# A change to a kernel

A Trainium2 kernel in Tile. Each change is traced through the code before it is run; then its result is given, and at the end why.

## The inputs

From the reference program:

~~~python
kernel_name = 'mk_flamingo_gated_d4_seqx_r4_1f1cdb'
~~~

The reference program's inputs, by name, type and shape:

~~~text
x: float32 [1, 2048, 256]
ctx_1024: float32 [1, 1601, 256]
mask_BxS2_if0: int32 [1, 1601]
mask_BxSxS2_bf0: bool [1, 2048, 1601]
mask_BxS2_bf0: bool [1, 1601]
g_xattn: float32 [4]
g_ffn: float32 [4]
L0_xattn_Wk: float32 [256, 256]
L0_xattn_bk: float32 [256]
L0_xattn_Wv: float32 [256, 256]
L0_xattn_bv: float32 [256]
L0_xattn_Wq: float32 [256, 256]
L0_xattn_bq: float32 [256]
L0_xattn_Woff: float32 [80, 256]
L0_xattn_boff: float32 [80]
L0_xattn_Wo: float32 [256, 256]
L0_xattn_bo: float32 [256]
L0_ffn_w1: float32 [1024, 256]
L0_ffn_conv_w: float32 [1024, 1, 3]
L0_ffn_conv_b: float32 [1024]
L0_ffn_w2: float32 [256, 1024]
L1_xattn_Wq: float32 [256, 256]
L1_xattn_bq: float32 [256]
L1_xattn_Wk: float32 [256, 256]
L1_xattn_bk: float32 [256]
L1_xattn_Wv: float32 [256, 256]
L1_xattn_bv: float32 [256]
L1_xattn_Wo: float32 [256, 256]
L1_xattn_bo: float32 [256]
L1_ffn_w_gate: float32 [1024, 256]
L1_ffn_w_up: float32 [1024, 256]
L1_ffn_w_down: float32 [256, 1024]
L2_xattn_Wq: float32 [256, 256]
L2_xattn_Wk: float32 [256, 256]
L2_xattn_Wv: float32 [256, 256]
L2_xattn_Wo: float32 [256, 256]
L2_ffn_shared_w1: float32 [1024, 256]
L2_ffn_shared_b1: float32 [1024]
L2_ffn_shared_w2: float32 [256, 1024]
L2_ffn_shared_b2: float32 [256]
L2_ffn_router_w: float32 [8, 256]
L2_ffn_router_b: float32 [8]
L2_ffn_spec_w1: float32 [8, 1024, 256]
L2_ffn_spec_b1: float32 [8, 1024]
L2_ffn_spec_w2: float32 [8, 256, 1024]
L2_ffn_spec_b2: float32 [8, 256]
L3_xattn_Wq: float32 [256, 256]
L3_xattn_Wkv: float32 [256, 512]
L3_xattn_Wout: float32 [256, 256]
L3_xattn_bout: float32 [256]
L3_ffn_router_w: float32 [8, 256]
L3_ffn_w1: float32 [8, 1024, 256]
L3_ffn_b1: float32 [8, 1024]
L3_ffn_w2: float32 [8, 256, 1024]
L3_ffn_b2: float32 [8, 256]
~~~

## The kernel

This version passes the check below. Parts that the changes do not touch are left out, as marked.

~~~python
from contextlib import ExitStack
import concourse.bass as bass
import concourse.tile as tile
from concourse import mybir
from concourse.masks import make_causal_mask, make_identity
from concourse._compat import with_exitstack
F32 = mybir.dt.float32
F32R = mybir.dt.float32r
F16 = mybir.dt.float16
BF16 = mybir.dt.bfloat16
I32 = mybir.dt.int32
U32 = mybir.dt.uint32
# ... lines 13 to 15 left out
AX = mybir.AxisListType
P = 128
S = 2048
S2 = 1601
D = 256
H = 16
HD = 16
NK = 5
HK = H * NK
FF = 1024
NE = 8
NC = S // P
EPS = 1e-5
NEG = -1e30
MAGIC = 12582912.0
VW = 17
VT = 4 * VW + 16
SW = (S2 + 3) // 4
TROWS = S2 + 3
# ... lines 35 to 40 stand in the diff
    const = ctx.enter_context(tc.tile_pool(name="const", bufs=1))
    res = ctx.enter_context(tc.tile_pool(name="res", bufs=1))
    sm = ctx.enter_context(tc.tile_pool(name="sm", bufs=2))
    psum = ctx.enter_context(tc.tile_pool(name="psum", bufs=2, space=bass.MemoryType.PSUM))
    dram = ctx.enter_context(tc.tile_pool(name="dram", bufs=1, space=bass.MemoryType.DRAM))
    def ps_two(name):
        return psum.tile([P, 2, 512], F32, tag="mx", name=name)
    def ps_st(name):
        return psum.tile([P, 512], F32, tag="st", name=name)
    def ps_acc(name):
        return psum.tile([P, 512], F32, tag="ac", name=name, bufs=1)
    def ps_one(name):
        return psum.tile([P, 512], F32, tag="ms", name=name, bufs=1)
    def row(pool, ap, n, name, tag=None):
        t = pool.tile([P, n], ap.dtype, tag=tag or name, name=name)
        nc.sync.dma_start(t, ap.partition_broadcast(P))
        return t
    def load(pool, ap, name, tag=None, bufs=None):
        t = pool.tile(list(ap.shape), ap.dtype, tag=tag or name, name=name, bufs=bufs)
        nc.sync.dma_start(t, ap)
        return t
    x = res.tile([P, NC, D], F32, tag="x", name="x")
    for c in range(NC - 1, -1, -4):
# ... lines 64 to 67 left out
    diag = const.tile([P, 3 * P], F32, tag="diag", name="diag")
    nc.gpsimd.memset(diag, 0.0)
    nc.gpsimd.affine_select(
        out=diag, in_=diag, compare_op=ALU.not_equal, fill=1.0, base=P - 1,
        pattern=[[-1, 3 * P]], channel_multiplier=1,
    )
    ident = diag[:, P - 1 : 2 * P - 1]
    down1 = diag[:, P - 2 : 2 * P - 2]
    down1_in = diag[:, 2 * P - 2 : 3 * P - 2]
    up1 = diag[:, P : 2 * P]
    up1_in = diag[0:1, 0:P]
    ident_b = const.tile([P, P], BF16, tag="ident_b", name="ident_b")
    nc.vector.tensor_copy(ident_b, ident)
    cmask = const.tile([P, P], BF16, tag="cmask", name="cmask")
    make_causal_mask(nc, cmask, mask_val=NEG)
    cmaskT = const.tile([P, P], BF16, tag="cmaskT", name="cmaskT")
    nc.gpsimd.memset(cmaskT, 0.0)
    nc.gpsimd.affine_select(
# ... lines 86 to 91 stand in the diff
    nc.scalar.activation(gates, gates, AF.Tanh)
    def gate_x(i):
        return gates[:, i : i + 1]
    def gate_f(i):
        return gates[:, 4 + i : 5 + i]
    def add_gated(pool, c, o, gate, bias=None):
        if bias is not None:
            t = pool.tile([P, D], F32, tag="og", name=f"og_{c}", bufs=1)
            nc.vector.tensor_tensor(t, o, bias, ALU.add)
            o = t
        nc.vector.scalar_tensor_tensor(x[:, c, :], o, gate, x[:, c, :], ALU.mult, ALU.add)
    def rsqrt(out_, v, n, name):
        y = sm.tile([P, n], F32, tag=f"rsy{n}", name=f"rsy_{name}")
        t = sm.tile([P, n], F32, tag=f"rst{n}", name=f"rst_{name}")
        yi = y.bitcast(I32)
        nc.vector.tensor_scalar(yi, v.bitcast(I32), 1, None, ALU.logical_shift_right)
        nc.vector.tensor_scalar(yi, yi, -1.0, float(0x5F3759DF), ALU.mult, ALU.add)
        for k in range(3):
            nc.vector.scalar_tensor_tensor(t, y, -0.5, y, ALU.mult, ALU.mult)
            nc.vector.tensor_tensor(t, t, v, ALU.mult)
# ... lines 112 to 118 stand in the diff
            nc.vector.bn_stats(st, x[:, c0 + i, :])
            nc.vector.bn_aggr(mv[:, i, :], st)
        v = sm.tile([P, n], F32, tag=f"va{n}", name=f"va_{name}")
# ... lines 122 to 128 stand in the diff
                ALU.subtract, ALU.mult,
            )
        return xn
    def turned(xT, xn, n, name):
        for dd in range(2):
            pt = ps_one(f"lnT_{name}_{dd}")
            for i in range(n):
                nc.tensor.transpose(
                    pt[:, i * P : (i + 1) * P], xn[:, i, dd * P : (dd + 1) * P], ident
                )
            nc.scalar.copy(xT[:, dd, : n * P], pt[:, : n * P])
    def quantised(outs, ins, pool, name, width):
        n = len(ins)
        am = sm.tile([P, n, 2], F32, tag=f"am{n}", name=f"am_{name}")
        for i, t in enumerate(ins):
            nc.vector.tensor_reduce(
                am[:, i, 0:1], t, AX.X, ALU.max, apply_absolute_value=True
# ... lines 146 to 150 left out
        for i, (t, o) in enumerate(zip(ins, outs)):
            nc.vector.tensor_scalar(t, t, am[:, i, 1:2], MAGIC, ALU.mult, ALU.add)
            nc.vector.tensor_scalar(o, t, MAGIC, None, ALU.subtract)
        return am[:, :, 0]
    def ternary(out_, w, name, ones):
        ws = const.tile([P, 2], F32, tag=f"ws_{name}", name=f"ws_{name}")
        w = w.rearrange("p c n -> p (c n)")
        nc.vector.tensor_reduce(ws[:, 1:2], w, AX.X, ALU.add, apply_absolute_value=True)
        pt = ps_one(f"wsum_{name}")
        nc.tensor.matmul(pt[:, 0:1], ones, ws[:, 1:2], start=True, stop=True)
        nc.vector.tensor_scalar(
            ws[:, 0:1], pt[:, 0:1], 1.0 / (D * FF), 1e-5, ALU.mult, ALU.max
# ... lines 163 to 165 left out
        nc.vector.tensor_scalar(w, w, MAGIC, 1.0, ALU.subtract, ALU.min)
        nc.vector.tensor_scalar(
            out_.rearrange("p c n -> p (c n)"), w, -1.0, None, ALU.max
        )
        return ws[:, 0:1]
    def power(out_, m, e, name):
        o = out_.bitcast(I32)
        nc.vector.tensor_scalar(out_[:, 0:1], m, 1e-30, None, ALU.max)
        nc.vector.tensor_scalar(o[:, 0:1], o[:, 0:1], 0x7F800000, None, ALU.bitwise_and)
        nc.vector.tensor_scalar(
            o[:, 0:1], o[:, 0:1], -1.0, float((254 + e) << 23), ALU.mult, ALU.add
        )
        nc.vector.tensor_scalar(
            o[:, 1:2], o[:, 0:1], -1.0, float(254 << 23), ALU.mult, ALU.add
        )
    kd = {
        li: dram.tile([H, 64, K2 + (S if li == 3 else 0)], F32, tag=f"kd{li}", name=f"kd{li}")
        for li in (1, 2, 3)
    }
    md = dram.tile([S, K2], BF16, tag="md", name="md")
    w1d = dram.tile([P, 12, FF], F16, tag="w1d", name="w1d")
    w2d = dram.tile([P, 8, D], BF16, tag="w2d", name="w2d")
    wgd = dram.tile([P, 4, FF], BF16, tag="wgd", name="wgd")
    wdd = dram.tile([P, 8, D], BF16, tag="wdd", name="wdd")
    vd = {
        li: dram.tile(
            [4, P, NCK + (NC if li == 3 else 0), VT], F32, tag=f"vd{li}", name=f"vd{li}"
        )
        for li in (1, 2, 3)
    }
    blocks = [(t0, 512) for t0 in range(S - 512, -1, -512)]
    def aux_rows(pool):
        t = pool.tile([P, 8], F32, tag="auxc", name="auxc")
        ti = pool.tile([P, 2], I32, tag="auxi", name="auxi")
        nc.gpsimd.iota(ti[:, 0:1], pattern=[[0, 1]], base=0, channel_multiplier=1)
        nc.vector.tensor_scalar(ti[:, 1:2], ti[:, 0:1], 15, None, ALU.bitwise_and)
        nc.vector.tensor_scalar(ti[:, 0:1], ti[:, 0:1], 47, None, ALU.bitwise_and)
        nc.vector.tensor_copy(t[:, 0:2], ti)
        one, pad, tmp = t[:, 2:3], t[:, 3:4], t[:, 4:5]
        nc.vector.tensor_scalar(pad, t[:, 1:2], float(PADROW), None, ALU.is_equal)
        nc.vector.tensor_scalar(one, t[:, 0:1], 2.5, None, ALU.is_lt)
        lo = 32 + AUXB
        nc.vector.tensor_scalar(tmp, t[:, 0:1], lo - 0.5, None, ALU.is_gt)
        nc.vector.tensor_tensor(one, one, tmp, ALU.add)
        nc.vector.tensor_scalar(tmp, t[:, 0:1], lo + 2.5, None, ALU.is_gt)
        nc.vector.tensor_tensor(one, one, tmp, ALU.subtract)
        return one, pad
    def keys(pool, li, w, bias, src, s0, n_all, at, last=0):
        for ee in range(2):
            hi = pool.tile([P, n_all + last], F32R, tag="khi", name=f"khi{li}_{ee}_{at}")
            lo = pool.tile([P, n_all + last], F32R, tag="klo", name=f"klo{li}_{ee}_{at}")
            for n0 in range(0, n_all, 512):
                n = min(512, n_all - n0)
                pk = ps_st(f"pk{li}_{ee}_{at + n0}")
                for dd in range(2):
                    nc.tensor.matmul(
                        pk[:, :n], w[:, dd, ee * P : (ee + 1) * P],
                        src[:, dd, s0 + n0 : s0 + n0 + n], start=dd == 0, stop=dd == 1,
                    )
                h = hi[:, n0 : n0 + n]
                if bias is None:
                    nc.scalar.copy(h, pk[:, :n])
                    nc.vector.tensor_tensor(
                        lo[:, n0 : n0 + n], pk[:, :n], h.bitcast(F32), ALU.subtract
                    )
                else:
                    b = bias[:, ee : ee + 1]
                    nc.scalar.activation(h, pk[:, :n], AF.Identity, bias=b)
                    nc.vector.scalar_tensor_tensor(
                        lo[:, n0 : n0 + n], pk[:, :n], b, h.bitcast(F32), ALU.add, ALU.subtract
                    )
            for t in (hi, lo) if last else ():
                nc.vector.tensor_copy(
                    t[:, n_all:], t[:, n_all - 1 : n_all].bitcast(F32).to_broadcast([P, last])
# ... lines 240 to 245 left out
    def value_tiles(pool):
        ts = []
        for i in range(3):
# ... lines 249 to 253 left out
            ts.append(t)
        return ts
    def values(ts, li, w, bias, src, s0, n_all, ci0):
        for i in range((n_all + P - 1) // P):
            kp = min(P, n_all - i * P)
            pv = ps_st(f"pv{li}_{ci0 + i}")
            for dd in range(2):
                nc.tensor.matmul(
                    pv[:kp, :D], src[:, dd, s0 + i * P : s0 + i * P + kp], w[:, dd, :],
# ... lines 263 to 267 left out
            if bias is not None:
                nc.vector.tensor_tensor(
                    o4, i4, bias[:kp].rearrange("p (g j d) -> p g j d", g=4, d=HD), ALU.add
# ... lines 271 to 274 left out
    table = dram.tile([H * TROWS, 64], F32, tag="table", name="table")
    def gather_table(pool, cT):
        wk = load(pool, a["L0_wk"], "wk0", tag="wk")
        wv = load(pool, a["L0_wv"], "wv0", tag="wv")
        bk = row(pool, a["L0_bk"], D, "bk0")
        bv = row(pool, a["L0_bv"], D, "bv0")
# ... lines 281 to 287 left out
        for kc in range(NCK):
# ... lines 289 to 291 left out
            pt = ps_st(f"pkv_{kc}")
            for i, (w, bias) in enumerate(((wk, bk), (wv, bv))):
                for dd in range(2):
                    nc.tensor.matmul(
                        pt[:kp, i * D : (i + 1) * D], cT[:, dd, k0 : k0 + kp], w[:, dd, :],
                        start=dd == 0, stop=dd == 1,
                    )
                nc.vector.tensor_tensor(
                    kv[:kp, :, i * HD : (i + 1) * HD],
                    pt[:kp, i * D : (i + 1) * D].rearrange("p (h d) -> p h d", d=HD),
                    bias[:kp].rearrange("p (h d) -> p h d", d=HD),
# ... lines 303 to 306 left out
    def sampled_setup(s0, pool):
        w = {
            "wq": load(s0, a["L0_wq"], "wq0"),
            "woff": load(s0, a["L0_woff"], "woff0"),
            "wo": load(s0, a["L0_wo"], "wo0"),
            "bqp": load(s0, a["L0_bqp"], "bqp0"),
            "bq4": row(s0, a["L0_bq"], D, "bq0"),
            "boff": row(s0, a["L0_boff"], HK, "boff0"),
            "bo": row(s0, a["L0_bo"], D, "bo0"),
        }
        nc.vector.tensor_scalar(w["bq4"], w["bq4"], 0.25, None, ALU.mult)
        mi = pool.tile([P, S2], I32, tag="mi", name="mi")
# ... lines 319 to 321 left out
        ln = s0.tile([P, 4], F32, tag="ln", name="ln")
        L, rL, nL, nan = (ln[:, i : i + 1] for i in range(4))
        nc.vector.tensor_reduce(L, mf, AX.X, ALU.add)
        nc.vector.tensor_scalar(L, L, 1.0, None, ALU.subtract)
# ... lines 326 to 329 left out
        def counted(n, pattern, base, cm, name):
            ti = pool.tile([P, n], I32, tag="ti", name=f"{name}_i")
            view = ti if len(pattern) == 1 else ti.rearrange("p (h k) -> p h k", k=NK)
            nc.gpsimd.iota(view, pattern=pattern, base=base, channel_multiplier=cm)
            t = s0.tile([P, n], F32, tag=name, name=name)
            nc.vector.tensor_copy(t, ti)
# ... lines 336 to 344 left out
    def sampled_in(s2, w, c):
        xn = normed(s2, c, 1, f"s{c}")
        xT = s2.tile([P, 2, P], F32, tag="xT0", bufs=1, name=f"xT0_{c}")
        pt = ps_one(f"xT0p_{c}")
        for dd in range(2):
# ... lines 350 to 361 left out
        for dd in range(2):
# ... lines 363 to 365 left out
        for ee in range(2):
            nc.scalar.activation(
                qT[:, ee, :], pq[:, ee * P : (ee + 1) * P], AF.Identity,
                bias=w["bqp"][:, ee : ee + 1],
# ... lines 370 to 372 left out
        po = ps_one(f"poff_{c}")
# ... lines 374 to 383 left out
        f0 = s2.tile([P, HK], F32, tag="f0", name=f"f0_{c}", bufs=1)
        f1 = s2.tile([P, HK], F32, tag="f1", name=f"f1_{c}", bufs=1)
        L, rL, nL = w["L"], w["rL"], w["nL"]
# ... lines 387 to 406 left out
        for u in range(NU):
            g = s2.tile([P, ku, 64], F32, tag="g", name=f"g_{c}_{u}", bufs=NU + 1)
            for k in range(ku):
                nc.gpsimd.indirect_dma_start(
                    out=g[:, k, :], out_offset=None, in_=table[:, :],
                    in_offset=bass.IndirectOffsetOnAxis(
# ... lines 413 to 418 left out
    def sampled_out(s2, w, c, q4, ww, gs):
# ... lines 420 to 433 left out
        s1 = sm.tile([P, H, NK], F32, tag="s1", name=f"s1_{c}", bufs=2)
# ... lines 435 to 463 left out
        pt = ps_one(f"cxT_{c}")
        for dd in range(2):
# ... lines 466 to 470 left out
        po = ps_one(f"po0_{c}")
        for dd in range(2):
# ... lines 473 to 476 left out
    def conv_setup(f0, pool, ones):
        w1 = load(pool, a["L0_w1"], "L0w1", tag="fw", bufs=1)
        s1 = ternary(w1, w1, "l0w1", ones)
# ... lines 480 to 502 left out
        w2 = load(pool, a["L0_w2"], "L0w2", tag="fw", bufs=1)
# ... lines 504 to 508 left out
        cb = row(f0, a["conv_b"], FF, "cb")
# ... lines 510 to 523 left out
    def conv_in(fp, w, c):
        xn = normed(fp, c, 1, f"c{c}")
# ... lines 526 to 528 left out
        pt = ps_one(f"xqT_{c}")
        for dd in range(2):
# ... lines 531 to 534 left out
        p2 = pt[:, :D].rearrange("p (d n) -> p d n", d=2)
# ... lines 536 to 544 left out
    def conv_chunk(fp, w, c, w1c, w2q):
        sx = w["sx"]
        pt = ps_one(f"cs_{c}")
# ... lines 548 to 564 left out
        for t in range(3):
            ph = ps_two(f"cph_{c}_{t}")
# ... lines 567 to 583 left out
    def down(fp, c, q, w2, coef, name):
        hT = fp.tile([P, 8, P], BF16, tag="p", bufs=7, name=f"{name}hT_{c}")
        pt = ps_two(f"{name}pt_{c}")
# ... lines 587 to 592 left out
        po = ps_one(f"{name}po_{c}")
# ... lines 594 to 598 left out
        for n, dst in (("wg", wgd[:, 0:2, :]), ("wu", wgd[:, 2:4, :]), ("wd", wdd)):
# ... lines 600 to 610 left out
    def gated_chunk(fp, w, c, wg, wd):
        xn = normed(fp, c, 1, f"g{c}")
        q = fp.tile([P, D], BF16, tag="xqb", bufs=1, name=f"gqb_{c}")
        s = quantised([q], [xn[:, 0, :]], fp, f"gx{c}", D)
        pt = ps_one(f"gqT_{c}")
        for dd in range(2):
# ... lines 617 to 620 left out
        xT = fp.tile([P, 2, P], BF16, tag="xTg", bufs=1, name=f"xTg_{c}")
        nc.scalar.copy(xT.rearrange("p d n -> p (d n)"), pt[:, :D])
        h = fp.tile([P, FF], F32, tag="h", name=f"gh_{c}")
        for nh in range(2):
            p2 = ps_two(f"gp_{c}_{nh}")
# ... lines 626 to 639 left out
        nc.vector.tensor_reduce(m, h, AX.X, ALU.max, apply_absolute_value=True)
# ... lines 641 to 652 left out
    for i in range(1):
        mpad_.append(const.tile([P, 4, P], BF16, tag=f"mpad{i}", name=f"mpad{i}"))
# ... lines 655 to 672 left out
    def queries(bp, w, t0, n, qd):
        li = w["li"]
        xn = normed(bp, t0 // P, n // P, f"a{li}_{t0}", tag="h")
        xT = bp.tile([P, 2, n], F32, tag="h", name=f"xTa{li}_{t0}")
# ... lines 677 to 715 left out
    def scored(bp, w, t0, n, g, qd, masks):
        li, mode = w["li"], w["mode"]
        nm = f"{li}_{t0}_{g}"
# ... lines 719 to 727 left out
        for t in range(2):
            h2 = slice(4 * g + 2 * t, 4 * g + 2 * t + 2)
            kt.append(bp.tile([P, kd[li].shape[2]], F32R, tag="kt", name=f"kt{nm}_{t}", bufs=w["kbufs"]))
# ... lines 731 to 733 left out
            q.append(bp.tile([P, n], F32R, tag="q", name=f"q{nm}_{t}", bufs=4))
# ... lines 735 to 740 left out
        for t, i in [(t, i) for t in range(2) for i in range(ni)]:
# ... lines 742 to 766 left out
            for pi, k0 in enumerate(starts):
                ps = ps_two(f"ps{nm}_{i}_{t}_{pi}")
                m0, m1 = max(k0, d0), min(k0 + wd, d0 + P)
# ... lines 770 to 797 left out
        pt = ps_one(f"nm{nm}")
# ... lines 799 to 810 left out
    def weighed(bp, w, t0, n, g, masks, kt, v, q, todo):
        mode, nm, ni = w["mode"], f"{w['li']}_{t0}_{g}", n // P
        acc = ps_acc(f"acc{nm}")
        for m, (ci, k0, kp, at, diagonal) in enumerate(todo):
            ps_ = []
            for j in range(4):
                t, hh = divmod(j, 2)
# ... lines 818 to 834 left out
                p = bp.tile([P, 512], F32, tag="p", name=f"p{nm}_{ci}_{j}", bufs=7)
                nc.scalar.activation(p[:kp, at:n], st[:kp, at:n], AF.Exp)
                ps_.append(p)
            for j, p in enumerate(ps_):
                nc.tensor.matmul(
                    acc[32 * j : 32 * j + 32, at:n], v[:kp, ci, j * VW : j * VW + 32],
                    p[:kp, at:n], start=m == 0, stop=m == len(todo) - 1,
                )
        raw = bp.tile([P, n], F32, tag="raw", name=f"raw{nm}", bufs=1)
        nc.scalar.copy(raw, acc[:, :n])
        return raw
    def settled(bp, w, t0, n, g, raw, o):
        nm, ni = f"{w['li']}_{t0}_{g}", n // P
        tr = ps_one(f"tr{nm}")
        for i in range(ni):
            nc.tensor.transpose(tr[:, i * P : (i + 1) * P], raw[:, i * P : (i + 1) * P], ident)
        tr3 = tr[:, :n].rearrange("p (i e) -> p i e", e=32)
        rs = sm.tile([P, ni * 4], F32, tag="rs", name=f"rs{nm}")
        nc.vector.tensor_scalar(rs, tr3[:, :, HD], 1e-30, None, ALU.max)
        nc.vector.reciprocal(rs, rs)
        nc.vector.tensor_tensor(
            o[:, :, g * 64 : g * 64 + 64].rearrange("p i (j d) -> p i j d", d=HD),
            tr3[:, :, 0:HD].rearrange("p (i j) d -> p i j d", j=4),
            rs.rearrange("p (i j) -> p i j", j=4).unsqueeze(3).to_broadcast([P, ni, 4, HD]),
            ALU.mult,
        )
    def project(bp, w, t0, n, o):
        li = w["li"]
        for i in range(n // P):
            c = t0 // P + i
            pt = ps_one(f"oT{li}_{c}")
            for dd in range(2):
                nc.tensor.transpose(
                    pt[:, dd * P : (dd + 1) * P], o[:, i, dd * P : (dd + 1) * P], ident
                )
            oT = bp.tile([P, 2, P], F32, tag="oT", name=f"oTs{li}_{c}", bufs=1)
            nc.scalar.copy(oT.rearrange("p c n -> p (c n)"), pt[:, :D])
            po = ps_one(f"po{li}_{c}")
            for dd in range(2):
                nc.tensor.matmul(
                    po[:, :D], oT[:, dd, :], w["wo"][:, dd, :], start=dd == 0, stop=dd == 1
                )
            add_gated(bp, c, po[:, :D], gate_x(li), w["bo"])
    def attend(bp, units, finish):
        before = None
        for unit in units + [None]:
            now = None
            if unit is not None:
                now = scored(bp, *unit())
            if before is not None:
                finish(before, weighed(bp, *before))
            before = now
    class Inflow:
        PACE = 84.0
        def __init__(self, pool, w):
            self.pool, self.w = pool, w
            self.c, self.now, self.due = NC, 0.0, 0.0
            self.ahead = sampled_in(pool, w, NC - 1)
# ... lines 893 to 905 left out
    def first_part():
# ... lines 907 to 910 left out
        with ExitStack() as st:
            s0 = st.enter_context(tc.tile_pool(name="s0", bufs=1))
            s2 = st.enter_context(tc.tile_pool(name="s2", bufs=2))
            f0 = st.enter_context(tc.tile_pool(name="f0", bufs=1))
            ap_ = st.enter_context(tc.tile_pool(name="ap", bufs=1))
            EARLY = 4
            with tc.tile_pool(name="pro", bufs=1) as pro:
                cT = pro.tile([P, 2, S2], F32, tag="cT", name="cT")
                nc.sync.dma_start(cT, a["ctxT"].rearrange("(c p) k -> p c k", p=P))
                sw = sampled_setup(s0, pro)
# ... lines 921 to 924 left out
                one, pad = aux_rows(const)
                aux = pro.tile([P, K2], F32R, tag="aux", name="aux")
                kpr = row(pro, a["kpm"], SW, "kpr").bitcast(U8)
                npad = const.tile([P, 1], F32, tag="npad", name="npad")
# ... lines 929 to 931 left out
                cw = conv_setup(f0, pro, ones)
# ... lines 933 to 935 left out
                for li in (1, 2, 3):
                    if li == 1:
# ... lines 938 to 940 left out
                        nc.vector.tensor_scalar(
                            aux[:, S2:], kpr[:, S2 - 1 : S2].to_broadcast([P, K2 - S2]),
# ... lines 943 to 952 left out
                    if li == 3:
                        for n0 in range(0, S, 512):
# ... lines 955 to 959 left out
                    wk = load(pro, a[f"L{li}_wk"], f"L{li}wk", tag="wk")
                    wv = load(pro, a[f"L{li}_wv"], f"L{li}wv", tag="wv")
                    kb = vb = None
                    if li == 1:
                        kb = load(pro, a["L1_bk"], "L1bk")
                        vb = row(pro, a["L1_bv"], D, "L1bv")
                    keys(pro, li, wk, kb, cT, 0, S2, 0, K2 - S2)
# ... lines 967 to 969 left out
                gw = gated_setup(f0, pro, ones)
# ... lines 971 to 979 left out
            bp = st.enter_context(tc.tile_pool(name="bp", bufs=2))
            fp = st.enter_context(tc.tile_pool(name="fp", bufs=1))
            done_in = NC
            for t0, n in blocks:
                c0, c1 = t0 // P, (t0 + n) // P
                for c in range(done_in - 1, max(c0 - 2, -1), -1):
                    inflow.need(c)
                    conv_in(fp, cw, c)
                done_in = max(c0 - 1, 0)
                w1c = load(fp, w1d, f"w1c_{t0}", tag="fwa")
                w2q = load(fp, w2d, f"w2q_{t0}", tag="fwb")
                for c in range(c1 - 1, c0 - 1, -1):
# ... lines 992 to 994 left out
                for li in (1, 2):
# ... lines 996 to 1009 left out
                    if li == 1:
                        wg = load(fp, wgd, f"wg_{t0}", tag="fwa")
                        wd = load(fp, wdd, f"wd_{t0}", tag="fwb")
                        for c in range(c0, c1):
# ... lines 1014 to 1016 left out
    def third_attention(qds):
        with ExitStack() as st:
            ap_ = st.enter_context(tc.tile_pool(name="ap3", bufs=1))
            bp = st.enter_context(tc.tile_pool(name="bp3", bufs=2))
            w = attention_setup(ap_, 3)
            w["kbufs"] = 4
            wk = load(ap_, a["L3_wk"], "L3wk_", tag="wk")
            wv = load(ap_, a["L3_wv"], "L3wv_", tag="wv")
            vts = value_tiles(ap_)
            os_ = {}
            def unit(t0, n, g):
                if g == 0:
                    os_[t0] = bp.tile([P, n // P, D], F32, tag="o", name=f"o3_{t0}")
                    xT = queries(bp, w, t0, n, qds[3, t0])
                    keys(bp, 3, wk, None, xT, 0, n, K2 + t0)
                    values(vts, 3, wv, None, xT, 0, n, NCK + t0 // P)
                return w, t0, n, g, qds[3, t0], None
            def finish(u, raw):
                _, t0, n, g = u[:4]
                settled(bp, *u[:4], raw, os_[t0])
                if g == 3:
                    project(bp, w, t0, n, os_[t0])
            attend(
                bp,
                [
                    (lambda t0=t0, n=n, g=g: unit(t0, n, g))
                    for t0, n in sorted(blocks) for g in range(4)
# ... lines 1044 to 1082 stand in the diff
                rk = rank.unsqueeze(1).to_broadcast([P, 4, NE])
                nc.vector.tensor_reduce(m[:, :, 0:1], r, AX.X, ALU.max)
                nc.vector.tensor_tensor(r, r, wide(0), ALU.subtract)
                nc.scalar.activation(r, r, AF.Exp)
# ... lines 1087 to 1095 stand in the diff
                    nc.vector.tensor_reduce(m[:, :, 2:3], o, AX.X, ALU.max)
# ... lines 1097 to 1167 stand in the diff
        return np.ascontiguousarray(t)
    def split(wT):
        return con(wT.reshape(wT.shape[0] // P, P, wT.shape[1]).transpose(1, 0, 2))
    def byp(t):
        return con(t.reshape(-1, P).T)
    def words(t):
        o = np.zeros((t.shape[0], -(-t.shape[1] // 4) * 4), bool)
        o[:, : t.shape[1]] = t
        return o.view(np.int32)
    o = {
        "x": con(v["x"][0]),
        "ctxT": con(v["ctx_1024"][0].T),
        "mask": con(v["mask_BxS2_if0"][0]),
        "am": words(v["mask_BxSxS2_bf0"][0]),
        "kpm": words(v["mask_BxS2_bf0"])[0],
# ... lines 1183 to 1214 left out
    def experts(i, kind, w1, b1, w2, b2):
        def each(f, t):
            return f(t) if kind == "s" else np.stack([f(u) for u in t])
        o[f"L{i}_{kind}w1"] = each(lambda t: split(t.T), w1)
        o[f"L{i}_{kind}w2"] = each(lambda t: split(t.T), w2)
        o[f"L{i}_{kind}b1"] = each(byp, b1)
        o[f"L{i}_{kind}b2"] = b2
    f = {n[7:]: t for n, t in v.items() if n.startswith("L2_ffn_")}
    experts(2, "s", f["shared_w1"], f["shared_b1"], f["shared_w2"], f["shared_b2"])
    experts(2, "e", f["spec_w1"], f["spec_b1"], f["spec_w2"], f["spec_b2"])
# ... lines 1225 to 1227 left out
    experts(3, "e", f["w1"], f["b1"], f["w2"], f["b2"])
    o["L3_rw"] = split(f["router_w"].T)
    return {n: con(t) for n, t in o.items()}
def _program(arrays):
    import concourse.bacc as bacc
    nc = bacc.Bacc("TRN2", target_bir_lowering=False, num_devices=1)
    aps = {
        n: nc.dram_tensor(f"in_{n}_dram", t.shape, mybir.dt.from_np(t.dtype), kind="ExternalInput").ap()
        for n, t in arrays.items()
    }
    out = nc.dram_tensor("out_0_dram", (S, D), F32, kind="ExternalOutput").ap()
# ... lines 1239 to 1241 left out
def kernel(**inputs):
# ... lines 1243 to 1247 left out
    return r.results[0]["out_0_dram"].reshape(1, S, D)
~~~

## The check

Each version is built for the chip and then run in the instruction-level simulator with its race detector on. The run must end, and the outputs must be finite and agree with the reference within bounds. A version can fail by a data race, a semaphore race, a deadlock, NaN or inf, wrong values, a read of memory that it has not written, or a refusal by the build. The simulator fills memory that was never written with NaN and refuses most reads of bytes that still belong to an earlier tile. Tile gives a tile its slot at its first write; tiles of one tag take their slots in the order in which the code first writes them, while other ready work may be reordered; a deadlock over slots is found when the kernel is built.

## Change 1, to the kernel above

~~~diff
--- before.py
+++ after.py
@@ -35,6 +35,10 @@
 K2 = S2 + 7
 NCK = (S2 + P - 1) // P
 AUX, AUXB, PADROW = 0, 4, 8
+NTB = 12
+WROW = 8 * FF
+NT = (2 * S + NE * (P - 1)) // P
+XS = 256.0
 @with_exitstack
 def flamingo_kernel(ctx: ExitStack, tc: tile.TileContext, a: dict, out: bass.AP):
     nc = tc.nc
@@ -86,6 +90,16 @@
         out=cmaskT, in_=cmaskT, compare_op=ALU.is_ge, fill=NEG, base=0,
         pattern=[[1, P]], channel_multiplier=-1,
     )
+    before_b = const.tile([P, P], BF16, tag="before_b", name="before_b")
+    nc.gpsimd.memset(before_b, 1.0)
+    nc.gpsimd.affine_select(
+        out=before_b, in_=before_b, compare_op=ALU.is_gt, fill=0.0, base=0,
+        pattern=[[1, P]], channel_multiplier=-1,
+    )
+    ones_b = const.tile([P, P], BF16, tag="ones_b", name="ones_b")
+    nc.gpsimd.memset(ones_b, 1.0)
+    ones3 = const.tile([3, P], F32, tag="ones3", name="ones3")
+    nc.gpsimd.memset(ones3, 1.0)
     gates = const.tile([P, 8], F32, tag="gates", name="gates")
     nc.sync.dma_start(gates[:, 0:4], a["g_xattn"].partition_broadcast(P))
     nc.sync.dma_start(gates[:, 4:8], a["g_ffn"].partition_broadcast(P))
@@ -112,7 +126,7 @@
             nc.vector.scalar_tensor_tensor(
                 out_ if k == 2 else y, t, 1.5, y, ALU.add, ALU.mult
             )
-    def normed(pool, c0, n, name, tag="xn"):
+    def normed(pool, c0, n, name, tag="xn", out_=None, scale=None):
         mv = sm.tile([P, n, 2], F32, tag=f"mv{n}", name=f"mv_{name}")
         for i in range(n):
             st = sm.tile([P, 6], F32, tag="bnst", name=f"bnst_{name}_{i}")
@@ -122,7 +136,9 @@
         rstd = sm.tile([P, n], F32, tag=f"rstd{n}", name=f"rstd_{name}")
         nc.vector.tensor_scalar(v, mv[:, :, 1], EPS, None, ALU.add)
         rsqrt(rstd, v, n, name)
-        xn = pool.tile([P, n, D], F32, tag=tag, name=f"xn_{name}")
+        if scale is not None:
+            nc.vector.tensor_scalar(rstd, rstd, scale, None, ALU.mult)
+        xn = pool.tile([P, n, D], F32, tag=tag, name=f"xn_{name}") if out_ is None else out_
         for i in range(n):
             nc.vector.tensor_scalar(
                 xn[:, i, :], x[:, c0 + i, :], mv[:, i, 0:1], rstd[:, i : i + 1],
@@ -1044,39 +1060,159 @@
                 ],
                 finish,
             )
+    we = {
+        2: dram.tile([NE + 1, P, WROW], F16, tag="we2", name="we2"),
+        3: dram.tile([NE, P, WROW], F16, tag="we3", name="we3"),
+    }
+    et = {li: dram.tile([n, P, NTB], F32, tag=f"et{li}", name=f"et{li}") for li, n in ((2, NE + 1), (3, NE))}
+    xbuf = dram.tile([NT * P, D], F32, tag="xbuf", name="xbuf")
+    ybuf = dram.tile([NT * P, D], F32, tag="ybuf", name="ybuf")
+    def clear_rows(pool):
+        z = pool.tile([P, D], F32, tag="zrow", name="zrow")
+        nc.vector.memset(z, 0.0)
+        for t in range(NT):
+            nc.sync.dma_start(xbuf[t * P : (t + 1) * P, :], z)
+    def expert_weights(pool, li, n, kind, e):
+        nm = f"{li}_{n}"
+        w1, w2, b1 = (
+            a[f"L{li}_{kind}{w}"] if kind == "s" else a[f"L{li}_{kind}{w}"][e]
+            for w in ("w1", "w2", "b1")
+        )
+        tb = pool.tile([P, NTB], F32, tag="tb", name=f"tb{nm}", bufs=2)
+        nc.sync.dma_start(tb[:, 0:8], b1)
+        raws = []
+        m = sm.tile([P, 4], F32, tag="em", name=f"em{nm}")
+        for i, w in enumerate((w1, w2)):
+            r = pool.tile([P, 2 * FF], F32, tag="eraw", name=f"eraw{nm}_{i}", bufs=3)
+            nc.sync.dma_start(r, w.rearrange("p c n -> p (c n)"))
+            nc.vector.tensor_reduce(
+                m[:, i : i + 1], r, AX.X, ALU.max, apply_absolute_value=True
+            )
+            raws.append(r)
+        nc.vector.tensor_reduce(m[:, 2:3], tb[:, 0:8], AX.X, ALU.max, apply_absolute_value=True)
+        pt = ps_one(f"em{nm}")
+        nc.tensor.transpose(pt[0:3, 0:P], m[:, 0:3], ident)
+        m3 = sm.tile([3, 4], F32, tag="em3", name=f"em3{nm}")
+        nc.vector.tensor_reduce(m3[:, 3:4], pt[0:3, 0:P], AX.X, ALU.max)
+        nc.vector.tensor_scalar(m3[:, 0:3], ident[0:3, 0:3], m3[:, 3:4], None, ALU.mult)
+        nc.tensor.matmul(pt[:, P : P + 3], ones3, m3[:, 0:3], start=True, stop=True)
+        s = sm.tile([P, 8], F32, tag="es", name=f"es{nm}")
+        nc.vector.tensor_copy(s[:, 0:3], pt[:, P : P + 3])
+        nc.vector.tensor_scalar(s[:, 3:4], s[:, 0:1], 256.0, s[:, 2:3], ALU.mult, ALU.add)
+        p1, p2, ph = (sm.tile([P, 2], F32, tag=f"ep{i}", name=f"ep{i}{nm}") for i in range(3))
+        power(p1, s[:, 0:1], 12, nm)
+        power(p2, s[:, 1:2], 12, nm)
+        power(ph, s[:, 3:4], 13, nm)
+        nc.vector.tensor_scalar(tb[:, 8:9], p1[:, 1:2], 1.0 / XS, None, ALU.mult)
+        nc.vector.tensor_copy(tb[:, 9:10], ph[:, 0:1])
+        nc.vector.tensor_tensor(tb[:, 10:11], ph[:, 1:2], p2[:, 1:2], ALU.mult)
+        nc.vector.memset(tb[:, 11:12], 0.0)
+        nc.sync.dma_start(et[li][n], tb)
+        for i, (r, p) in enumerate(zip(raws, (p1, p2))):
+            o = pool.tile([P, 2, 2 * FF], F16, tag="eout", name=f"eout{nm}_{i}", bufs=2)
+            nc.scalar.mul(o[:, 0, :], r, p[:, 0:1])
+            nc.vector.scalar_tensor_tensor(
+                o[:, 1, :], r, p[:, 0:1], o[:, 0, :], ALU.mult, ALU.subtract
+            )
+            nc.scalar.dma_start(
+                we[li][n, :, i * 4 * FF : (i + 1) * 4 * FF], o.rearrange("p a n -> p (a n)")
+            )
+    def expert(pool, nm, wt, tb, xh, n, out_):
+        w1 = wt[:, 0 : 4 * FF].rearrange("p (a d f) -> p a d f", a=2, d=2)
+        w2 = wt[:, 4 * FF : 8 * FF].rearrange("p (a k d) -> p a k d", a=2, k=8)
+        hh = pool.tile([P, 2, 8, n], F16, tag="hh", name=f"hh{nm}", bufs=2)
+        nf = 1024 // n
+        for f0 in range(0, 8, nf):
+            ph = ps_two(f"eh{nm}_{f0}").rearrange("p a n -> p (a n)").rearrange(
+                "p (f n) -> p f n", n=n
+            )
+            h = pool.tile([P, nf, n], F32, tag="eh", name=f"h{nm}_{f0}", bufs=2)
+            for f in range(nf):
+                fs = slice((f0 + f) * P, (f0 + f + 1) * P)
+                for k, (dd, aw, ax) in enumerate(
+                    (d, *u) for d in range(2) for u in ((0, 0), (0, 1), (1, 0))
+                ):
+                    nc.tensor.matmul(
+                        ph[:, f, :], w1[:, aw, dd, fs], xh[:, ax, dd, :],
+                        start=k == 0, stop=k == 5,
+                    )
+                nc.scalar.activation(
+                    h[:, f, :], ph[:, f, :], AF.Gelu_apprx_tanh,
+                    bias=tb[:, f0 + f : f0 + f + 1], scale=tb[:, 8:9],
+                )
+            h0, h1 = hh[:, 0, f0 : f0 + nf, :], hh[:, 1, f0 : f0 + nf, :]
+            nc.vector.tensor_scalar(h0, h, tb[:, 9:10], None, ALU.mult)
+            nc.vector.scalar_tensor_tensor(h1, h, tb[:, 9:10], h0, ALU.mult, ALU.subtract)
+        for i in range(n // P):
+            py = ps_st(f"ey{nm}_{i}")
+            for k in range(8):
+                for u, (ah, aw) in enumerate(((0, 0), (0, 1), (1, 0))):
+                    nc.tensor.matmul(
+                        py[:, :D], hh[:, ah, k, i * P : (i + 1) * P], w2[:, aw, k, :],
+                        start=k == 0 and u == 0, stop=k == 7 and u == 2,
+                    )
+            out_(i, py[:, :D], tb[:, 10:11])
     def moe(li, shared, eps):
         L = f"L{li}"
+        nb = NE + 1 if shared else NE
         with tc.tile_pool(name=f"{L}m", bufs=1) as m0, tc.tile_pool(name=f"{L}n", bufs=2) as m2:
-            xT = m0.tile([P, 2, S], F32, tag="xTm", name=f"{L}xTm")
             rw = load(m0, a[f"{L}_rw"], f"{L}rw")
             rb = row(m0, a[f"{L}_rb"], NE, f"{L}rb") if shared else None
+            b2 = m0.tile([nb, D], F32, tag="b2", name=f"{L}b2")
+            nc.sync.dma_start(b2[0:NE, :], a[f"{L}_eb2"])
+            if shared:
+                nc.sync.dma_start(b2[NE:nb, :], a[f"{L}_sb2"].unsqueeze(0))
             rank = m0.tile([P, NE], F32, tag="rank", name=f"{L}rank")
             ranki = m0.tile([P, NE], I32, tag="ranki", name=f"{L}ranki")
             nc.gpsimd.iota(ranki, pattern=[[-1, NE]], base=NE, channel_multiplier=0)
             nc.vector.tensor_copy(rank, ranki)
             pr = m0.tile([P, NC, NE], F32, tag="pr", name=f"{L}pr")
-            comb = m0.tile([P, NC, NE], F32, tag="comb", name=f"{L}comb")
+            comb = m0.tile([P, NC, nb], F32, tag="comb", name=f"{L}comb")
+            if shared:
+                nc.vector.memset(comb[:, :, NE:nb], 1.0)
+            hot = [m0.tile([P, NC, NE], F32, tag=f"hot{k}", name=f"{L}hot{k}") for k in range(2)]
+            wk = m0.tile([P, NC, 2], F32, tag="wk", name=f"{L}wk")
             acc = m0.tile([P, NC, D], F32, tag="acc", name=f"{L}acc")
+            xn = m0.tile([P, NC, D], F32, tag="xnm", name=f"{L}xnm")
+            if shared:
+                wt = m0.tile([P, WROW], F16, tag="wts", name=f"{L}wts")
+                nc.sync.dma_start(wt, we[li][NE])
+                tb = load(m0, et[li][NE], f"{L}tbs", tag="tbs")
             for b in range(4):
-                xn = normed(m2, 4 * b, 4, f"{L}{b}")
-                turned(xT[:, :, 512 * b : 512 * b + 512], xn, 4, f"{L}{b}")
+                bs = slice(4 * b, 4 * b + 4)
+                normed(None, 4 * b, 4, f"{L}{b}", out_=xn[:, bs, :], scale=XS)
+                xT = m2.tile([P, 2, 512], F32, tag="xTm", name=f"{L}xTm_{b}")
+                if shared:
+                    xh = m2.tile([P, 2, 2, 512], F16, tag="xhm", name=f"{L}xhm_{b}")
+                for dd in range(2):
+                    pt = ps_one(f"{L}lnT_{b}_{dd}")
+                    for i in range(4):
+                        nc.tensor.transpose(
+                            pt[:, i * P : (i + 1) * P], xn[:, 4 * b + i, dd * P : (dd + 1) * P],
+                            ident,
+                        )
+                    nc.scalar.copy(xT[:, dd, :], pt)
+                    if shared:
+                        nc.scalar.copy(xh[:, 0, dd, :], pt)
+                        nc.vector.tensor_tensor(
+                            xh[:, 1, dd, :], xT[:, dd, :], xh[:, 0, dd, :], ALU.subtract
+                        )
                 pl = ps_acc(f"{L}pl_{b}")
                 for i in range(4):
-                    c = 4 * b + i
                     for dd in range(2):
                         nc.tensor.matmul(
-                            pl[:, i * NE : (i + 1) * NE], xT[:, dd, c * P : (c + 1) * P],
+                            pl[:, i * NE : (i + 1) * NE], xT[:, dd, i * P : (i + 1) * P],
                             rw[:, dd, :], start=dd == 0, stop=dd == 1,
                         )
-                bs = slice(4 * b, 4 * b + 4)
                 r = pr[:, bs, :]
                 pl = pl[:, : 4 * NE].rearrange("p (c e) -> p c e", e=NE)
                 if shared:
-                    nc.vector.tensor_tensor(
-                        r, pl, rb.unsqueeze(1).to_broadcast([P, 4, NE]), ALU.add
+                    nc.vector.scalar_tensor_tensor(
+                        r, pl, 1.0 / XS, rb.unsqueeze(1).to_broadcast([P, 4, NE]),
+                        ALU.mult, ALU.add,
                     )
                 else:
-                    nc.vector.tensor_copy(r, pl)
+                    nc.vector.tensor_scalar(r, pl, 1.0 / XS, None, ALU.mult)
                 m = sm.tile([P, 4, 3], F32, tag="rm", name=f"{L}rm_{b}")
                 def wide(i):
                     return m[:, :, i : i + 1].to_broadcast([P, 4, NE])
@@ -1087,9 +1223,8 @@
                 nc.vector.tensor_reduce(m[:, :, 0:1], r, AX.X, ALU.add)
                 nc.vector.reciprocal(m[:, :, 0:1], m[:, :, 0:1])
                 nc.vector.tensor_tensor(r, r, wide(0), ALU.mult)
-                hot = []
                 for k in range(2):
-                    o = sm.tile([P, 4, NE], F32, tag=f"hot{k}", name=f"{L}hot{k}_{b}")
+                    o = hot[k][:, bs, :]
                     nc.vector.tensor_reduce(m[:, :, k : k + 1], r, AX.X, ALU.max)
                     nc.vector.tensor_tensor(o, r, wide(k), ALU.is_equal)
                     nc.vector.tensor_tensor(o, o, rk, ALU.mult)
@@ -1097,71 +1232,160 @@
                     nc.vector.tensor_tensor(o, wide(2), rk, ALU.is_equal)
                     if k == 0:
                         nc.vector.scalar_tensor_tensor(r, o, -2.0, r, ALU.mult, ALU.add)
-                    hot.append(o)
                 nc.vector.tensor_tensor(m[:, :, 2:3], m[:, :, 0:1], m[:, :, 1:2], ALU.add)
                 if eps:
                     nc.vector.tensor_scalar(m[:, :, 2:3], m[:, :, 2:3], eps, None, ALU.add)
                 nc.vector.reciprocal(m[:, :, 2:3], m[:, :, 2:3])
                 for k in range(2):
                     nc.vector.tensor_tensor(
-                        m[:, :, k : k + 1], m[:, :, k : k + 1], m[:, :, 2:3], ALU.mult
-                    )
-                    nc.vector.tensor_tensor(hot[k], hot[k], wide(k), ALU.mult)
-                nc.vector.tensor_tensor(comb[:, bs, :], hot[0], hot[1], ALU.add)
-            experts = ([("s", 0)] if shared else []) + [("e", e) for e in range(NE)]
-            for n, (kind, e) in enumerate(experts):
-                src = [a[f"{L}_{kind}{w}"] for w in ("w1", "w2", "b1", "b2")]
-                if kind == "e":
-                    src = [s[e] for s in src]
-                pool = m0
-                w1 = load(pool, src[0], f"{L}w1_{n}", tag="fa", bufs=2)
-                w2 = load(pool, src[1], f"{L}w2_{n}", tag="fb", bufs=2)
-                b1 = load(m2, src[2], f"{L}b1_{n}", tag="b1")
-                b2 = row(m2, src[3], D, f"{L}b2_{n}", tag="b2")
-                for b in range(4):
-                    hT = m2.tile([P, 8, 512], F32, tag="hTm", name=f"{L}hT_{n}_{b}")
-                    for f2 in range(4):
-                        ph = ps_two(f"{L}ph_{n}_{b}_{f2}")
-                        for u in range(2):
-                            f = 2 * f2 + u
-                            for dd in range(2):
-                                nc.tensor.matmul(
-                                    ph[:, u, :], w1[:, dd, f * P : (f + 1) * P],
-                                    xT[:, dd, 512 * b : 512 * b + 512], start=dd == 0, stop=dd == 1,
-                                )
-                            nc.scalar.activation(
-                                hT[:, f, :], ph[:, u, :], AF.Gelu_apprx_tanh, bias=b1[:, f : f + 1]
-                            )
-                    for i in range(4):
+                        wk[:, bs, k : k + 1], m[:, :, k : k + 1], m[:, :, 2:3], ALU.mult
+                    )
+                t = sm.tile([P, 4, NE], F32, tag="rt", name=f"{L}rt_{b}")
+                cb = comb[:, bs, 0:NE]
+                w0, w1 = (wk[:, bs, k : k + 1].to_broadcast([P, 4, NE]) for k in range(2))
+                nc.vector.tensor_tensor(t, hot[1][:, bs, :], w1, ALU.mult)
+                nc.vector.tensor_tensor(cb, hot[0][:, bs, :], w0, ALU.mult)
+                nc.vector.tensor_tensor(cb, cb, t, ALU.add)
+                for i in range(4):
+                    c = 4 * b + i
+                    pt = ps_one(f"{L}cT_{c}")
+                    nc.tensor.transpose(pt[0:nb, 0:P], comb[:, c, :], ident)
+                    ct = m2.tile([nb, P], F32, tag="ct", name=f"{L}ct_{c}")
+                    nc.scalar.copy(ct, pt[0:nb, 0:P])
+                    nc.tensor.matmul(pt[:, D : 2 * D], ct, b2, start=True, stop=True)
+                    nc.scalar.copy(acc[:, c, :], pt[:, D : 2 * D])
+                if shared:
+                    def add(i, y, s, b=b):
                         c = 4 * b + i
-                        po = (ps_acc if i % 2 else ps_one)(f"{L}pe_{n}_{c}")
-                        for f in range(8):
-                            nc.tensor.matmul(
-                                po[:, :D], hT[:, f, i * P : (i + 1) * P], w2[:, f, :],
-                                start=f == 0, stop=f == 7,
-                            )
-                        if kind == "s":
-                            nc.vector.tensor_tensor(acc[:, c, :], po[:, :D], b2, ALU.add)
-                        else:
-                            t = m2.tile([P, D], F32, tag="og", name=f"{L}oe_{n}_{c}")
-                            nc.vector.tensor_tensor(t, po[:, :D], b2, ALU.add)
-                            we = comb[:, c, e : e + 1]
-                            if n == 0:
-                                nc.vector.tensor_scalar(acc[:, c, :], t, we, None, ALU.mult)
-                            else:
-                                nc.vector.scalar_tensor_tensor(
-                                    acc[:, c, :], t, we, acc[:, c, :], ALU.mult, ALU.add
-                                )
-                        if n == len(experts) - 1:
-                            add_gated(m2, c, acc[:, c, :], gate_f(li))
+                        nc.vector.scalar_tensor_tensor(
+                            acc[:, c, :], y, s, acc[:, c, :], ALU.mult, ALU.add
+                        )
+                    expert(m2, f"{L}s{b}", wt, tb, xh, 512, add)
+            def wide3(name):
+                return m0.tile([P, NC, NE], F32, tag=name, name=f"{L}{name}")
+            cnt = m0.tile([P, NC, NE], BF16, tag="cnt", name=f"{L}cnt")
+            nc.vector.tensor_tensor(cnt, hot[0], hot[1], ALU.add)
+            pc = ps_acc(f"{L}pc")
+            n1 = NC * NE
+            cf = cnt.rearrange("p c e -> p (c e)")
+            nc.tensor.matmul(pc[:, 0:n1], before_b, cf, start=True, stop=True)
+            nc.tensor.matmul(pc[:, n1 : 2 * n1], ones_b, cf, start=True, stop=True)
+            tot, s0, s1 = wide3("tot"), wide3("sc0"), wide3("sc1")
+            nc.vector.tensor_copy(
+                tot, pc[:, n1 : 2 * n1].rearrange("p (c e) -> p c e", e=NE)
+            )
+            src = tot
+            for k in range(4):
+                d, dst = 1 << k, (s0, s1)[k % 2]
+                nc.vector.tensor_copy(dst[:, 0:d, :], src[:, 0:d, :])
+                nc.vector.tensor_tensor(
+                    dst[:, d:, :], src[:, d:, :], src[:, : NC - d, :], ALU.add
+                )
+                src = dst
+            e8 = m0.tile([P, 4, NE], F32, tag="e8", name=f"{L}e8")
+            i8 = m0.tile([P, NE], I32, tag="i8", name=f"{L}i8")
+            nc.vector.tensor_scalar(e8[:, 0, :], src[:, NC - 1, :], float(P - 1), None, ALU.add)
+            nc.vector.tensor_copy(i8, e8[:, 0, :])
+            nc.vector.tensor_scalar(i8, i8, 7, None, ALU.logical_shift_right)
+            nc.vector.tensor_copy(e8[:, 0, :], i8)
+            nc.vector.tensor_copy(e8[:, 1, :], e8[:, 0, :])
+            cur = 1
+            for d in (1, 2, 4):
+                o = 3 - cur
+                nc.vector.tensor_copy(e8[:, o, 0:d], e8[:, cur, 0:d])
+                nc.vector.tensor_tensor(
+                    e8[:, o, d:], e8[:, cur, d:], e8[:, cur, : NE - d], ALU.add
+                )
+                cur = o
+            nc.vector.tensor_tensor(e8[:, 3, :], e8[:, cur, :], e8[:, 0, :], ALU.subtract)
+            nc.vector.tensor_scalar(e8[:, 3, :], e8[:, 3, :], float(P), None, ALU.mult)
+            nc.vector.tensor_tensor(src, src, tot, ALU.subtract)
+            nc.vector.tensor_tensor(
+                src, src, pc[:, 0:n1].rearrange("p (c e) -> p c e", e=NE), ALU.add
+            )
+            nc.vector.tensor_tensor(
+                src, src, e8[:, 3:4, :].to_broadcast([P, NC, NE]), ALU.add
+            )
+            posf = m0.tile([P, 2, NC], F32, tag="posf", name=f"{L}posf")
+            pos = m0.tile([P, 2, NC], I32, tag="pos", name=f"{L}pos")
+            for k in range(2):
+                nc.vector.tensor_tensor(hot[k], hot[k], src, ALU.mult)
+                nc.vector.tensor_reduce(posf[:, k, :], hot[k], AX.X, ALU.add)
+            nc.vector.tensor_copy(pos, posf)
+            ti = m0.tile([1, NT], I32, tag="ti", name=f"{L}ti")
+            nc.gpsimd.iota(ti, pattern=[[1, NT]], base=0, channel_multiplier=0)
+            tf = m0.tile([1, 2, NT], F32, tag="tf", name=f"{L}tf")
+            nc.vector.tensor_copy(tf[:, 0, :], ti)
+            tq = m0.tile([1, NT, NE], F32, tag="tq", name=f"{L}tq")
+            nc.vector.tensor_tensor(
+                tq, tf[:, 0, :].unsqueeze(2).to_broadcast([1, NT, NE]),
+                e8[0:1, cur : cur + 1, :].to_broadcast([1, NT, NE]), ALU.is_ge,
+            )
+            nc.vector.tensor_reduce(tf[:, 1, :], tq, AX.X, ALU.add)
+            nc.vector.tensor_scalar(tf[:, 1, :], tf[:, 1, :], float(NE - 1), None, ALU.min)
+            nc.vector.tensor_copy(ti, tf[:, 1, :])
+            for c in range(NC):
+                for k in range(2):
+                    nc.gpsimd.indirect_dma_start(
+                        out=xbuf[:, :],
+                        out_offset=bass.IndirectOffsetOnAxis(
+                            ap=pos[:, k, c : c + 1].bitcast(U32), axis=0
+                        ),
+                        in_=xn[:, c, :], in_offset=None,
+                    )
+            for t in range(NT):
+                v = nc.values_load(
+                    ti[0:1, t : t + 1], engines=[mybir.EngineType.SP], min_val=0, max_val=NE - 1
+                )
+                wt = m2.tile([P, WROW], F16, tag="wt", name=f"{L}wt_{t}", bufs=3)
+                nc.sync.dma_start(
+                    wt, we[li][bass.ds(v, 1), :, :].rearrange("a p n -> (a p) n")
+                )
+                tb = m2.tile([P, NTB], F32, tag="tb", name=f"{L}tb_{t}", bufs=3)
+                nc.sync.dma_start(
+                    tb, et[li][bass.ds(v, 1), :, :].rearrange("a p n -> (a p) n")
+                )
+                xr = m2.tile([P, D], F32, tag="xr", name=f"{L}xr_{t}", bufs=3)
+                nc.scalar.dma_start(xr, xbuf[t * P : (t + 1) * P, :])
+                xh = m2.tile([P, 2, 2, P], F16, tag="xh", name=f"{L}xh_{t}")
+                pt = ps_one(f"{L}xp_{t}")
+                for dd in range(2):
+                    nc.tensor.transpose(
+                        pt[:, dd * P : (dd + 1) * P], xr[:, dd * P : (dd + 1) * P], ident
+                    )
+                p2 = pt[:, :D].rearrange("p (d n) -> p d n", d=2)
+                nc.scalar.copy(xh[:, 0, :, :], p2)
+                nc.vector.tensor_tensor(xh[:, 1, :, :], p2, xh[:, 0, :, :], ALU.subtract)
+                def put(i, y, s, t=t):
+                    yo = m2.tile([P, D], F32, tag="yo", name=f"{L}yo_{t}", bufs=3)
+                    nc.vector.tensor_scalar(yo, y, s, None, ALU.mult)
+                    nc.scalar.dma_start(ybuf[t * P : (t + 1) * P, :], yo)
+                expert(m2, f"{L}e{t}", wt, tb, xh, P, put)
+            for c in range(NC):
+                for k in range(2):
+                    g = m2.tile([P, D], F32, tag="yg", name=f"{L}yg_{c}_{k}", bufs=8)
+                    nc.gpsimd.indirect_dma_start(
+                        out=g, out_offset=None, in_=ybuf[:, :],
+                        in_offset=bass.IndirectOffsetOnAxis(
+                            ap=pos[:, k, c : c + 1].bitcast(U32), axis=0
+                        ),
+                    )
+                    nc.vector.scalar_tensor_tensor(
+                        acc[:, c, :], g, wk[:, c, k : k + 1], acc[:, c, :], ALU.mult, ALU.add
+                    )
+                add_gated(m2, c, acc[:, c, :], gate_f(li))
+                if li == 3:
+                    nc.sync.dma_start(out[c * P : (c + 1) * P, :], x[:, c, :])
     qds = first_part()
+    with tc.tile_pool(name="ew", bufs=1) as ew:
+        clear_rows(ew)
+        for n in range(NE + 1):
+            expert_weights(ew, 2, n, "e" if n < NE else "s", n)
+        for n in range(NE):
+            expert_weights(ew, 3, n, "e", n)
     moe(2, True, 0.0)
     third_attention(qds)
     moe(3, False, 1e-8)
-    for c in range(0, NC, 4):
-        nc.sync.dma_start(
-            out[c * P : (c + 4) * P, :].rearrange("(c p) d -> p c d", p=P), x[:, c : c + 4, :]
-        )
 def _layout(v):
     import numpy as np
     def con(t):
~~~

### Trace

1. Hunks in order.
 - Constants: `NTB`, `WROW` = 8192, `NT` = (4096+1016)//128 = 39, `XS` = 256.
 - Consts: `before_b`, `ones_b` (bf16), `ones3` [3,128].
 - `normed`: optional `out_` and `scale`.
 - DRAM tiles `we`, `et`, `xbuf`, `ybuf`; helpers `clear_rows`, `expert_weights`, `expert`.
 - `moe`: dense experts become routed ones: counting matmuls, prefix scans, scatter to `xbuf`, 39 tiles with register-chosen weights, gather from `ybuf`.
 - Tail: pool `ew` before `moe`; the output store moves into `moe(3)`.

2. `before_b` keeps 1 where j − p > 0. `matmul(pc[:, 0:n1], before_b, cf)` gives row j the sum over p < j, an exclusive count inside a 128-token chunk. `ones_b` gives totals. Counts are 0 or 1 in bf16, exact, summed in fp32 PSUM. n1 = 128, so both groups use columns 0..255 of one bank. The second start clears bits, not data, as the Trainium skill's PSUM page states, and the first group is already complete. The values survive.

3. Chunk scan. k=0: tot→`s0`, d=1; k=1: `s0`→`s1`, d=2; k=2: `s1`→`s0`, d=4; k=3: `s0`→`s1`, d=8. Source and destination always differ, and `src` ends as the inclusive sum over 16 chunks. `tot` is untouched, so `src - tot` is exclusive.

4. Expert scan. Tiles per expert = (count+127)>>7, through int32, exact. `cur` goes 1→2→1→2; row 0 keeps the tile counts. Row 3 = row 2 − row 0, times 128: the start row. The worst sum of ceilings is floor(5112/128) = 39 = NT, so the largest `pos` is below 4992, the rows of `xbuf`. No scatter is out of bounds.

5. Tile owner: `tq` = t ≥ inclusive tile count, summed over experts. With counts 3 and 2, t=2 gives 0, t=3 gives 1, t=5 gives 2. Unused tail tiles clamp to 7. `ti` lies in 0..7, matching `values_load`. `ti` is rewritten after `tf[:, 0, :]` was copied from it, a tracked WAR.

6. Are duplicate scatter rows possible? Each (token, k) has its own slot: k=0 and k=1 name different experts because `r` drops by 2 at the first choice and probabilities are at most 1. The rank tie-break makes each `hot` one-hot. The skill's warning about repeated indices does not apply.

7. Is any padding row unwritten? `clear_rows` writes tiles 0..38 of `xbuf`; in `moe(3)` leftovers are finite rows of `moe(2)`. Every `ybuf` tile is written by `put`, t=0..38, before the gathers, whose `in_` names all of `ybuf`.

8. Do scatter, reads and gather race in DRAM? `out=xbuf[:, :]` names the whole tile, so each scatter conflicts with the clears, other scatters and the reads `xbuf[t * P ...]` in Tile's access history. Weight reads use `bass.ds(v, 1)` on tiles `we` and `et`, whose writes in `expert_weights` precede them. Queue order is not relied on; these are tracked accesses of Tile tiles.

9. `expert_weights`. w1 is [128,2,1024], w2 [128,8,256]: both 2048 wide, as `eraw`. `o` has 4096 halves, stored at i·4096, matching `wt[:, 0 : 4 * FF]`. `m[:, 0:3]` is fully written; the transpose gives 3 rows, the reduce writes `m3[:, 3:4]`, then identity times that is broadcast by `ones3`. All of `tb` 0..11 is written before its DMA. `eraw` has 3 slots for two live raws plus one.

10. fp16 ranges. `power(…,12)` scales the largest weight below 2^13. LayerNorm rows have |xn| ≤ 16, times 256 = 4096. The bound 256·max|w1| + max|b1| holds because the l1 norm is at most 256; `ph` puts h below 2^14. Does 266<<23 exceed int32? The sum 266·2^23 − E·2^23 is exact in fp32, and m ≥ 1e-30 gives E ≥ 27, so the result fits. Unscaling: `tb[:, 8]` = 1/(p1·256), `tb[:, 10]` = 1/(ph·p2). Consistent; the dropped lo·lo term is tiny.

11. Router: `xT` is 256 times larger and `1.0 / XS` undoes it on both branches, exactly. The bias products come from `ct` [nb,128] against `b2` [nb,256]; the shared column of `comb` is memset to 1. `acc` starts with these, then the shared expert adds, then the gathers multiply by `wk`. The original sum is reproduced.

12. `expert` PSUM. n=512: nf=2, one bank each. n=128: nf=8, four groups per bank, each finished (k=0..5) before the next begins, so clearing bits harms nothing. ACT reading group f while PE writes f+1 in the same bank is serialised by Tile's bank tracking. Tags remain 4+2+1+1 = 8 banks.

13. SBUF in `moe(2)`. m0: three 16384-byte tiles plus about 7.4 KB = 56576. m2: xTm 8192, xhm 8192, ct 1024, hh 32768, eh 8192, wt 49152, tb 192, xr 3072, xh 2048, yo 3072, yg 8192 = 124096. With `x` 16384 this is 197056, leaving about 15,800 of about 212,800 for const and sm. Printed const is near 5 KB and sm tiles are small; some of their lines are left out, so the total is likely but not proved to fit.

14. Slots: `wt`, `tb`, `xr`, `yo` have three each; `xr` of t waits only for PE transposes of t−3, needing no later ACT work. `hh` and `eh` have two, each read before the next pair. No cycle appears.

15. Operands. VectorE takes at most one PSUM input in each new line (`xh` low: `p2` and SBUF). All start at partition 0; the b2 row at partition 8 is a DMA. GpSimd touches only SBUF and DRAM. The names `em…` and `L2wk` occur twice across pools; whether the builder minds is not shown. Are 39 `values_load` results a register strain? Only SP is named; the Trainium skill does not say how many live registers are allowed.

16. Tail: `add_gated` on `x[:, c, :]` precedes the store of that chunk, and all 16 chunks are stored under `li == 3`.

17. No fault was established. The riskiest access is the data-dependent scatter and gather, closed by `NT` bounding `pos` and by whole-tile `xbuf[:, :]` and `ybuf[:, :]` tracking. What remains is build risk: SBUF space, registers, names. A pass is forecast.

Verdict before the run: it passes the check (chance of passing: 75 in 100).

### Result

The version passed the check.

## Why change 1 passed

A near version produced NaN or inf:

~~~text
NonfiniteError: tb2_0_26323 has 32 nan elements, 1.0416666666666665%
~~~

From that version to this one (the hunks that bear on the fault; 2 others are left out):

~~~diff
--- before.py
+++ after.py
@@ -37,5 +37,5 @@
 AUX, AUXB, PADROW = 0, 4, 8
 NTB = 12
-WROW = 8 * FF + 2 * NTB
+WROW = 8 * FF
 NT = (2 * S + NE * (P - 1)) // P
 XS = 256.0
@@ -1065,4 +1065,5 @@
         3: dram.tile([NE, P, WROW], F16, tag="we3", name="we3"),
     }
+    et = {li: dram.tile([n, P, NTB], F32, tag=f"et{li}", name=f"et{li}") for li, n in ((2, NE + 1), (3, NE))}
     xbuf = dram.tile([NT * P, D], F32, tag="xbuf", name="xbuf")
     ybuf = dram.tile([NT * P, D], F32, tag="ybuf", name="ybuf")
@@ -1107,5 +1108,5 @@
         nc.vector.tensor_tensor(tb[:, 10:11], ph[:, 1:2], p2[:, 1:2], ALU.mult)
         nc.vector.memset(tb[:, 11:12], 0.0)
-        nc.sync.dma_start(we[li][n, :, 8 * FF : WROW], tb.bitcast(F16))
+        nc.sync.dma_start(et[li][n], tb)
         for i, (r, p) in enumerate(zip(raws, (p1, p2))):
             o = pool.tile([P, 2, 2 * FF], F16, tag="eout", name=f"eout{nm}_{i}", bufs=2)
@@ -1117,8 +1118,7 @@
                 we[li][n, :, i * 4 * FF : (i + 1) * 4 * FF], o.rearrange("p a n -> p (a n)")
             )
-    def expert(pool, nm, wt, xh, n, out_):
+    def expert(pool, nm, wt, tb, xh, n, out_):
         w1 = wt[:, 0 : 4 * FF].rearrange("p (a d f) -> p a d f", a=2, d=2)
         w2 = wt[:, 4 * FF : 8 * FF].rearrange("p (a k d) -> p a k d", a=2, k=8)
-        tb = wt[:, 8 * FF : WROW].bitcast(F32)
         hh = pool.tile([P, 2, 8, n], F16, tag="hh", name=f"hh{nm}", bufs=2)
         nf = 1024 // n
@@ -1178,4 +1178,5 @@
                 wt = m0.tile([P, WROW], F16, tag="wts", name=f"{L}wts")
                 nc.sync.dma_start(wt, we[li][NE])
+                tb = load(m0, et[li][NE], f"{L}tbs", tag="tbs")
             for b in range(4):
                 bs = slice(4 * b, 4 * b + 4)
@@ -1341,4 +1342,8 @@
                     wt, we[li][bass.ds(v, 1), :, :].rearrange("a p n -> (a p) n")
                 )
+                tb = m2.tile([P, NTB], F32, tag="tb", name=f"{L}tb_{t}", bufs=3)
+                nc.sync.dma_start(
+                    tb, et[li][bass.ds(v, 1), :, :].rearrange("a p n -> (a p) n")
+                )
                 xr = m2.tile([P, D], F32, tag="xr", name=f"{L}xr_{t}", bufs=3)
                 nc.scalar.dma_start(xr, xbuf[t * P : (t + 1) * P, :])
~~~

The riskiest place is the fp32 table of each expert: eight biases, three scales and a zero column in `tb`. It stays fp32 throughout. `et` is a DRAM tile of dtype F32, `nc.sync.dma_start(et[li][n], tb)` stores it without a bitcast, and every later `tb` is an F32 tile filled from `et`.

The near version appended the table to the F16 weight rows with `tb.bitcast(F16)`. The named tile is `tb2_0`, which is `name=f"tb{nm}"` for `li` = 2, `n` = 0. 32 elements at 1.0416666666666665% make 3072 = 128·24, the F16 view of [128, 12] fp32.

Only the bias low halves can supply those NaNs: 128·8 = 1024 nearly random 16-bit words, of which about 1 in 32 has an all-ones fp16 exponent, so about 32. High halves would need a huge fp32 exponent, and the power-of-two scales have zero low halves. The numbers were therefore sound and only their view was NaN.

The deciding rule comes from the message: the simulator rejects NaN in an operand as typed by its access. The skill pages state no such rule. F16 to F16 is a plain copy of bytes, so harm on a chip is not expected; not run.

Routing also holds: `NT` = 39 bounds `pos` below 4992.

The trace in hindsight. The forecast was right. Step 4 decided the largest risk: 5112//128 = 39 tiles, so `pos` stays below 39·128 = 4992. Step 9 reached the table, "All of `tb` 0..11 is written before its DMA", but did not ask under which dtype it travels, the point on which the near version failed. The sums of step 13 recount: 56576 + 124096 + 16384 = 197056, leaving about 15,800 of about 212,800.

The pass settles the doubts of steps 13 and 15: space, the 39 `values_load` results and the repeated names did not stop the build. Step 13 rested partly on left-out const and sm lines.

To carry over. When fp32 data is packed into a 16-bit tile through a bitcast, check whether any access presents the raw halves as floats: in this simulator about 1 in 32 random low halves counts as an fp16 NaN, though a same-dtype copy only moves bytes.
